# A change to a kernel

A Trainium2 kernel in raw Bass. Each change is traced through the code before it is run; then its result is given, and at the end why.

## The reference

~~~python
import numpy as np
import jax
import jax.numpy as jnp
def _softmax(x, axis=-1):
    return jax.nn.softmax(x, axis=axis)
def _gelu(x):
    return jax.nn.gelu(x, approximate=True)
def _silu(x):
    return jax.nn.silu(x)
def _sigmoid(x):
    return jax.nn.sigmoid(x)
def _layernorm(x, axis=-1, eps=1e-05):
    m = jnp.mean(x, axis=axis, keepdims=True)
    v = jnp.var(x, axis=axis, keepdims=True)
    return (x - m) / jnp.sqrt(v + eps)
def _scatter_add(tgt, idx, src, axis=0):
    return tgt.at[idx].add(src)
def _segment_sum(src, seg, n):
    return jax.ops.segment_sum(src, seg, n)
kernel_name = 'mk_adj_resnorm_d1_adj_r2_f619af'
def setup_inputs(seed: int=0):
    np.random.seed(seed)
    _w = jnp.asarray
    def _rec_inputs():
        import jax
        import jax.numpy as jnp
        _gk = jax.random.key(seed)
        x = -0.0002928 + 1 * jax.random.normal(jax.random.fold_in(_gk, 1), (8, 1024, 128), jnp.float32)
        _w = (1.0 + jnp.arange(1024, dtype=jnp.float32)) ** (-0.5)
        _w = _w / _w.mean()
        _pij = jnp.clip(0.015625 * _w[:, None] * _w[None, :], 0.0, 1.0)
        _a = jax.random.uniform(jax.random.fold_in(_gk, 2), (8, 1024, 1024)) < _pij
        adj = _a.astype(jnp.int32)
        return (x, adj)
    x, adj = _rec_inputs()
    def _L0_gnn_setup():
        import jax, jax.numpy as jnp
        import numpy as np
        B, N, D_IN, D_OUT, R = (8, 1024, 128, 128, 4)
        key = jax.random.key(seed)
        k1, k2, k3, k4 = jax.random.split(key, 4)
        x = jax.random.normal(k1, (B, N, D_IN), dtype=jnp.float32)
        adj = jnp.zeros((1,), dtype=jnp.float32)
        relation = jax.random.randint(k2, (B, N, N), 0, R + 1, dtype=jnp.int32)
        weight = jax.random.normal(k3, (R, D_IN, D_OUT), dtype=jnp.float32) * 0.05
        bias = jax.random.normal(k4, (D_OUT,), dtype=jnp.float32) * 0.05
        return {'x': x, 'adj': adj, 'relation': relation, 'weight': weight, 'bias': bias}
    _L0_gnn_all = _L0_gnn_setup()
    _L0_gnn_in = {k: v for k, v in _L0_gnn_all.items() if k in ('adj', 'weight', 'bias')}
    del _L0_gnn_all
    return {'x': x, 'adj': adj, 'L0_gnn_adj': _L0_gnn_in['adj'], 'L0_gnn_weight': _L0_gnn_in['weight'], 'L0_gnn_bias': _L0_gnn_in['bias']}
def reference(x, adj, L0_gnn_adj, L0_gnn_weight, L0_gnn_bias):
    import jax
    import jax.numpy as jnp
    def _L0_gnn_ref(x, adj, relation, weight, bias):
        import jax, jax.numpy as jnp
        import numpy as np
        B, N, D_IN, D_OUT, R = (8, 1024, 128, 128, 4)
        rel_ids = jnp.arange(1, weight.shape[0] + 1, dtype=relation.dtype)
        masks = (relation[None] == rel_ids[:, None, None, None]).astype(x.dtype)
        h = jnp.einsum('rbnm,bmd->rbnd', masks, x)
        y = jnp.einsum('rbnd,rdo->bno', h, weight)
        return y + bias
    x = _layernorm(x + _L0_gnn_ref(x, L0_gnn_adj, adj, L0_gnn_weight, L0_gnn_bias), axis=-1)
    return x
_drawn_inputs = setup_inputs
def setup_inputs(seed=0):
    import zlib
    import numpy as np
    out = dict(_drawn_inputs(seed))
    spreads = {}
    factors = {}
    for name, (base, spread) in spreads.items():
        noise = np.random.default_rng([zlib.crc32(name.encode()), seed]).standard_normal(out[name].shape)
        drawn = base * np.exp(spread * noise) if base else spread * noise
        out[name] = jnp.asarray(drawn.astype(out[name].dtype))
    for name, factor in factors.items():
        out[name] = (out[name] * factor).astype(out[name].dtype)
    return out
~~~

## The kernel

This version passes the check below.

~~~python
import concourse.bass as bass
from concourse import mybir
from contextlib import ExitStack
Q = 4
LANES = 32
WORD = 2
HALVES = 2
PARTS = 3
SHARP = 20.0
def relational_layer(nc, x, adj, weight, bias, out):
    fp32, bf16, fp16 = mybir.dt.float32, mybir.dt.bfloat16, mybir.dt.float16
    i32, u32 = mybir.dt.int32, mybir.dt.uint32
    ALU, ACT, AX = mybir.AluOpType, mybir.ActivationFunctionType, mybir.AxisListType
    B, N, D = x.shape
    R = weight.shape[0]
    P = Q * LANES
    MQ = N // Q
    J = MQ // (WORD * LANES)
    TILES = J * WORD
    ROWS = N // HALVES
    G = ROWS // LANES
    PIECES = 2
    GP = G // PIECES
    NADJ = 4
    EPS = 1e-5
    CHUNKS = HALVES * B
    x_q = x.rearrange("b (q j k e) d -> b q k j (e d)", q=Q, j=J, k=LANES, e=WORD)
    out_q = out.rearrange("b (q j k e) d -> b q k j (e d)", q=Q, j=J, k=LANES, e=WORD)
    adj_q = adj.rearrange("b (h t k e) (q m) -> b h q e k t m", h=HALVES, k=LANES, e=WORD, q=Q)
    ctx = ExitStack()
    with ctx:
        def sb(name, shape, dt):
            return ctx.enter_context(nc.sbuf_tensor(name, shape, dt))
        def pb(name, shape, dt):
            return ctx.enter_context(nc.psum_tensor(name, shape, dt))
        def sem(name):
            return ctx.enter_context(nc.semaphore(name))
        adj_sb = sb("adj_sb", [P, NADJ, G, MQ], i32)
        mask = sb("mask", [P, 2, G, MQ], fp16)
        maskT = sb("maskT", [P, 2, G, J, LANES, WORD], fp16)
        x_sb = sb("x_sb", [P, 2, J, WORD * D], fp32)
        x_rest = sb("x_rest", [P, TILES * D], fp32)
        x_part = sb("x_part", [P, 2, PARTS, TILES, D], bf16)
        x_bias = sb("x_bias", [P, 2, TILES, D], fp32)
        h_sb = sb("h_sb", [P, 2, TILES, P], fp32)
        h_all = sb("h_all", [P, R, TILES, P], fp32)
        w_sb = sb("w_sb", [P, R, D], fp32)
        bias_sb = sb("bias_sb", [P, D], fp32)
        s_sb = sb("s_sb", [P, 2, TILES, D], fp32)
        stats = sb("stats", [P, 2, TILES, 6], fp32)
        small = sb("small", [P, 8, TILES], fp32)
        power = sb("power", [P, TILES], fp32)
        quarter = sb("quarter", [P, TILES], fp32)
        scale = sb("scale", [P, 2, TILES], fp32)
        shift = sb("shift", [P, 2, TILES], fp32)
        out_sb = sb("out_sb", [P, 2, TILES, D], fp32)
        sums = sb("sums", [P, 2, HALVES * PIECES], fp32)
        most = sb("most", [P, HALVES * PIECES], fp32)
        most_1 = sb("most_1", [P, 1], fp32)
        above = sb("above", [P, 1], fp32)
        scratch = sb("scratch", [P, 1], fp32)
        ones = sb("ones", [P, 1], fp32)
        flag = sb("flag", [1, 1], i32)
        minus_sharp = sb("minus_sharp", [P, 1], fp32)
        h_ps = pb("h_ps", [P, 2 * HALVES, ROWS], fp32)
        y_ps = pb("y_ps", [P, 2, TILES, D], fp32)
        const_loaded = sem("const_loaded")
        const_set = sem("const_set")
        x_loaded = [sem(f"x_loaded{s}") for s in range(2)]
        adj_loaded = [sem(f"adj_loaded{s}") for s in range(NADJ)]
        masked = sem("masked")
        tallied = sem("tallied")
        transposed = sem("transposed")
        x_split = sem("x_split")
        split_step = sem("split_step")
        biased = sem("biased")
        multiplied = sem("multiplied")
        h_copied = sem("h_copied")
        projected = sem("projected")
        added = sem("added")
        statistics = sem("statistics")
        scaled = sem("scaled")
        scale_step = sem("scale_step")
        normed = sem("normed")
        stored = [sem(f"stored{s}") for s in range(2)]
        flag_step = sem("flag_step")
        flag_counted = sem("flag_counted")
        flag_ready = sem("flag_ready")
        g_loaded = sem("g_loaded")
        g_split = sem("g_split")
        g_split_step = sem("g_split_step")
        g_masked = sem("g_masked")
        g_transposed = sem("g_transposed")
        g_multiplied = sem("g_multiplied")
        g_h_copied = sem("g_h_copied")
        g_projected = sem("g_projected")
        g_added = sem("g_added")
        g_statistics = sem("g_statistics")
        g_scaled = sem("g_scaled")
        g_scale_step = sem("g_scale_step")
        g_normed = sem("g_normed")
        g_stored = sem("g_stored")
        def load_adj(eng, b, hf, slot, quadrants, done):
            for q in quadrants:
                for e in range(WORD):
                    eng.dma_start(adj_sb[q * LANES:(q + 1) * LANES, slot].rearrange("p (t e) m -> p e t m", e=WORD)[:, e],
                                  adj_q[b, hf, q, e]).then_inc(done, 16)
        def load_x(eng, b, slot, done):
            for q in range(Q):
                eng.dma_start(x_sb[q * LANES:(q + 1) * LANES, slot], x_q[b, q]).then_inc(done, 16)
        def store(eng, b, slot, done):
            for q in range(Q):
                eng.dma_start(out_q[b, q], out_sb[q * LANES:(q + 1) * LANES, slot]
                              .rearrange("p (j e) d -> p j (e d)", j=J)).then_inc(done, 16)
        def split_x(pool, slot, step, step_base, split_done, bias_done):
            xs = x_sb[:, slot].rearrange("p j (e d) -> p (j e d)", e=WORD)
            xt = x_sb[:, slot].rearrange("p j (e d) -> p (j e) d", e=WORD)
            part = [x_part[:, slot, n].rearrange("p t d -> p (t d)") for n in range(PARTS)]
            nc.gpsimd.tensor_tensor(scratch[:, :], ones[:, :], ones[:, :], ALU.mult)
            nc.gpsimd.tensor_copy(part[0], xs).then_inc(step, 1)
            pool.wait_ge(step, step_base + 1)
            nc.gpsimd.tensor_tensor(x_rest[:, :], xs, part[0], ALU.subtract).then_inc(step, 1)
            pool.wait_ge(step, step_base + 2)
            nc.gpsimd.tensor_tensor(scratch[:, :], ones[:, :], ones[:, :], ALU.mult)
            nc.gpsimd.tensor_copy(part[1], x_rest[:, :]).then_inc(step, 1)
            pool.wait_ge(step, step_base + 3)
            nc.gpsimd.tensor_tensor(part[2], x_rest[:, :], part[1], ALU.subtract).then_inc(split_done, 1)
            nc.gpsimd.tensor_tensor(x_bias[:, slot], xt, bias_sb[:, :].unsqueeze(1).to_broadcast([P, TILES, D]),
                                    ALU.add).then_inc(bias_done, 1)
        def row_scales(pool, slot, step, base, done):
            st = stats[:, slot]
            even, odd, m2_even, m2_odd = st[:, :, 1], st[:, :, 4], st[:, :, 2], st[:, :, 5]
            a = [small[:, n] for n in range(8)]
            nc.gpsimd.tensor_tensor(a[0], even, odd, ALU.add)
            nc.gpsimd.tensor_tensor(a[1], even, odd, ALU.subtract)
            nc.gpsimd.tensor_tensor(a[2], m2_even, m2_odd, ALU.add).then_inc(step, 1)
            pool.wait_ge(step, base + 1)
            nc.gpsimd.tensor_tensor(a[3], a[1], a[1], ALU.mult)
            nc.gpsimd.tensor_scalar(a[4], a[2], 1.0 / D, EPS, ALU.mult, ALU.add).then_inc(step, 1)
            pool.wait_ge(step, base + 2)
            nc.gpsimd.tensor_tensor(a[5], a[3], quarter[:, :], ALU.mult).then_inc(step, 1)
            pool.wait_ge(step, base + 3)
            nc.gpsimd.tensor_tensor(a[6], a[4], a[5], ALU.add).then_inc(step, 1)
            pool.wait_ge(step, base + 4)
            nc.gpsimd.tensor_tensor(scale[:, slot], a[6], power[:, :], ALU.pow)
            nc.gpsimd.tensor_scalar(a[7], a[0], -0.5, 0.0, ALU.mult, ALU.add).then_inc(step, 1)
            pool.wait_ge(step, base + 5)
            nc.gpsimd.tensor_tensor(shift[:, slot], a[7], scale[:, slot], ALU.mult).then_inc(done, 1)
        def add_and_measure(dve, slot, add_done, add_count, stat_done):
            nc.vector.tensor_tensor(s_sb[:, slot], y_ps[:, slot], x_bias[:, slot], ALU.add).then_inc(add_done, 1)
            dve.wait_ge(add_done, add_count)
            for t in range(TILES):
                last = nc.vector.bn_stats(stats[:, slot, t, :], s_sb[:, slot, t, :])
            last.then_inc(stat_done, 1)
        def normalize(slot, done):
            for t in range(TILES):
                last = nc.vector.tensor_scalar(out_sb[:, slot, t, :], s_sb[:, slot, t, :], scale[:, slot, t:t + 1],
                                               shift[:, slot, t:t + 1], ALU.mult, ALU.add)
            last.then_inc(done, 1)
        def transpose_blocks(src, dst):
            return nc.vector.transpose(dst.rearrange("p g j i e -> p (g j i e)").bitcast(u32),
                                       src.rearrange("p g m -> p (g m)").bitcast(u32))
        def neighbour_products(hf, bank, slot):
            for j in range(J):
                for e in range(WORD):
                    for part in range(PARTS):
                        step = (j * WORD + e) * PARTS + part
                        last = nc.tensor.matmul(h_ps[:, bank], x_part[:, slot, part, j * WORD + e, :],
                                                maskT[:, hf, :, j, :, e],
                                                start=(step == 0), stop=(step == TILES * PARTS - 1))
            return last
        def by_tile(h, hf):
            quarters = slice(hf * Q // HALVES * LANES, (hf + 1) * Q // HALVES * LANES)
            return h[:, :, quarters].rearrange("p t (q k) -> p q t k", k=LANES)
        def by_half(h):
            return h.rearrange("p (q t k) -> p q t k", q=Q // HALVES, k=LANES)
        def project(h_of, slot, relations):
            for j in range(J):
                for e in range(WORD):
                    for r in range(relations):
                        last = nc.tensor.matmul(y_ps[:, slot, j * WORD + e, :], h_of(r)[:, j * WORD + e], w_sb[:, r, :],
                                                start=(r == 0), stop=(r == relations - 1))
            return last
        def over_batches(eng, step):
            def pair(u):
                for slot in range(2):
                    step(u, slot)
            pair(0)
            with eng.Fori(1, B // 2 - 1) as u:
                pair(u)
            pair(B // 2 - 1)
        def reached(n, least):
            return n >= least if type(n) is int else True
        def within(n, end):
            return n < end if type(n) is int else True
        def load_ahead(eng, u, slot, hf, quadrants):
            b = 2 * u + slot
            c = HALVES * b + hf
            if not within(c + 3, CHUNKS):
                return
            if reached(c, 1):
                eng.wait_ge(masked, PIECES * c)
            load_adj(eng, b + 1 + hf, 1 - hf, (HALVES * slot + hf + 3) % NADJ, quadrants,
                     adj_loaded[(HALVES * slot + hf + 3) % NADJ])
        block = ctx.enter_context(nc.Block())
        @block.sync
        def _(sp):
            load_x(sp, 0, 0, x_loaded[0])
            for c in range(3):
                load_adj(sp, c // HALVES, c % HALVES, c, (0, 1), adj_loaded[c])
                if c == 0:
                    sp.dma_start(w_sb[:, :, :], weight.rearrange("r d o -> d r o")).then_inc(const_loaded, 16)
                    sp.dma_start(bias_sb[:, :], bias.unsqueeze(0).to_broadcast([P, D])).then_inc(const_loaded, 16)
                    load_x(sp, 1, 1, x_loaded[1])
            def step(u, slot):
                b = 2 * u + slot
                for hf in range(HALVES):
                    load_ahead(sp, u, slot, hf, (0, 1))
                if within(b + 2, B):
                    sp.wait_ge(x_split, b + 1)
                    sp.wait_ge(biased, b + 1)
                    load_x(sp, b + 2, slot, x_loaded[slot])
                if reached(b, 2):
                    sp.wait_ge(normed, b - 1)
                    store(sp, b - 2, slot, stored[slot])
            over_batches(sp, step)
            for b in (B - 2, B - 1):
                sp.wait_ge(normed, b + 1)
                store(sp, b, b % 2, stored[b % 2])
            for slot in range(2):
                sp.wait_ge(stored[slot], 16 * Q * B // 2)
            sp.wait_ge(flag_ready, 1)
            again = sp.value_load(flag[0:1, 0:1], min_val=0, max_val=P)
            with sp.If(again > 0):
                sp.sem_inc(g_stored, 16 * Q)
                with sp.Fori(0, B) as b:
                    sp.wait_ge(g_stored, 16 * Q * (b + 1))
                    load_x(sp, b, 0, g_loaded)
                    for hf in range(HALVES):
                        load_adj(sp, b, hf, hf, range(Q), g_loaded)
                    sp.wait_ge(g_normed, b + 1)
                    store(sp, b, 0, g_stored)
                sp.wait_ge(g_stored, 16 * Q * (B + 1))
            sp.end_ifs()
        @block.gpsimd
        def _(pool):
            nc.gpsimd.memset(power[:, :], -0.5)
            nc.gpsimd.memset(quarter[:, :], 0.25)
            nc.gpsimd.memset(ones[:, :], 1.0)
            nc.gpsimd.memset(minus_sharp[:, :], -SHARP).then_inc(const_set, 1)
            pool.wait_ge(const_set, 1)
            pool.wait_ge(const_loaded, 32)
            def split(u, slot):
                b = 2 * u + slot
                pool.wait_ge(x_loaded[slot], 16 * Q * (u + 1))
                if reached(b, 2):
                    pool.wait_ge(multiplied, HALVES * (b - 1))
                    pool.wait_ge(added, b - 1)
                split_x(pool, slot, split_step, 3 * b, x_split, biased)
            def scales(b, slot):
                pool.wait_ge(statistics, b + 1)
                if reached(b, 2):
                    pool.wait_ge(normed, b - 1)
                row_scales(pool, slot, scale_step, 5 * b, scaled)
            def step(u, slot):
                b = 2 * u + slot
                if within(b + 1, B):
                    split(u + slot, 1 - slot)
                if reached(b, 1):
                    scales(b - 1, 1 - slot)
            split(0, 0)
            over_batches(pool, step)
            scales(B - 1, 1)
            pool.wait_ge(flag_ready, 1)
            again = pool.value_load(flag[0:1, 0:1], min_val=0, max_val=P)
            with pool.If(again > 0):
                with pool.Fori(0, B) as b:
                    pool.wait_ge(g_loaded, 16 * Q * (1 + WORD * HALVES) * (b + 1))
                    split_x(pool, 0, g_split_step, 3 * b, g_split, g_split)
                    pool.wait_ge(g_statistics, b + 1)
                    row_scales(pool, 0, g_scale_step, 5 * b, g_scaled)
            pool.end_ifs()
        @block.scalar
        def _(act):
            for c in range(3):
                load_adj(act, c // HALVES, c % HALVES, c, (2, 3), adj_loaded[c])
            act.wait_ge(const_set, 1)
            def copy_h(b, slot, hf):
                act.wait_ge(multiplied, HALVES * b + hf + 1)
                if reached(b, 2):
                    act.wait_ge(projected, b - 1)
                nc.scalar.copy(by_tile(h_sb[:, slot], hf), by_half(h_ps[:, HALVES * slot + hf])).then_inc(h_copied, 1)
            def step(u, slot):
                b = 2 * u + slot
                for hf in range(HALVES):
                    c = HALVES * b + hf
                    load_ahead(act, u, slot, hf, (2, 3))
                    s = HALVES * slot + hf
                    act.wait_ge(adj_loaded[s], 16 * Q * WORD * (u + 1))
                    if reached(c, 2):
                        act.wait_ge(transposed, PIECES * (c - 1))
                    if reached(b, 2):
                        act.wait_ge(tallied, b - 1)
                    for pc in range(PIECES):
                        g = slice(pc * GP, (pc + 1) * GP)
                        nc.scalar.activation(mask[:, hf, g].rearrange("p g m -> p (g m)"),
                                             adj_sb[:, s, g].rearrange("p g m -> p (g m)"), ACT.Exp,
                                             scale=SHARP, bias=minus_sharp[:, 0:1],
                                             accum_out=sums[:, slot, hf * PIECES + pc:hf * PIECES + pc + 1]
                                             ).then_inc(masked, 1)
                    if hf == 1:
                        copy_h(b, slot, 0)
                    elif reached(b, 1):
                        copy_h(b - 1, 1 - slot, 1)
            over_batches(act, step)
            copy_h(B - 1, 1, 1)
            act.wait_ge(flag_ready, 1)
            again = act.value_load(flag[0:1, 0:1], min_val=0, max_val=P)
            with act.If(again > 0):
                with act.Fori(0, B) as b:
                    with act.Fori(0, R) as r:
                        for hf in range(HALVES):
                            act.wait_ge(g_multiplied, HALVES * R * b + HALVES * r + hf + 1)
                            nc.scalar.copy(by_tile(h_all[:, r], hf), by_half(h_ps[:, hf])).then_inc(g_h_copied, 1)
            act.end_ifs()
        @block.vector
        def _(dve):
            nc.vector.memset(most[:, :], 0.0).then_inc(flag_step, 1)
            dve.wait_ge(flag_step, 1)
            def measure(b, slot):
                dve.wait_ge(projected, b + 1)
                dve.wait_ge(biased, b + 1)
                if reached(b, 2):
                    dve.wait_ge(normed, b - 1)
                    dve.wait_ge(scaled, b - 1)
                add_and_measure(dve, slot, added, b + 1, statistics)
            def finish(b, slot, u):
                dve.wait_ge(scaled, b + 1)
                if reached(u, 1):
                    dve.wait_ge(stored[slot], 16 * Q * u)
                normalize(slot, normed)
            def step(u, slot):
                b = 2 * u + slot
                for hf in range(HALVES):
                    c = HALVES * b + hf
                    if reached(c, 2):
                        dve.wait_ge(multiplied, c - 1)
                    for pc in range(PIECES):
                        dve.wait_ge(masked, PIECES * c + pc + 1)
                        g = slice(pc * GP, (pc + 1) * GP)
                        transpose_blocks(mask[:, hf, g], maskT[:, hf, g]).then_inc(transposed, 1)
                    if hf == 0 and reached(b, 2):
                        finish(b - 2, slot, u - 1)
                if reached(b, 1):
                    measure(b - 1, 1 - slot)
                    dve.wait_ge(tallied, b)
                nc.vector.tensor_tensor(most[:, :], most[:, :], sums[:, slot], ALU.max).then_inc(tallied, 1)
            over_batches(dve, step)
            dve.wait_ge(tallied, B)
            nc.vector.reduce_max(most_1[:, :], most[:, :], AX.X).then_inc(flag_step, 1)
            dve.wait_ge(flag_step, 2)
            nc.vector.tensor_scalar(above[:, :], most_1[:, :], GP * MQ + 0.5, None, ALU.is_gt).then_inc(flag_step, 1)
            finish(B - 2, 0, B // 2 - 1)
            measure(B - 1, 1)
            dve.wait_ge(flag_counted, 1)
            nc.vector.tensor_copy(flag[:, :], h_ps[0:1, 0, 0:1]).then_inc(flag_ready, 1)
            finish(B - 1, 1, B // 2 - 1)
            dve.wait_ge(flag_ready, 1)
            again = dve.value_load(flag[0:1, 0:1], min_val=0, max_val=P)
            with dve.If(again > 0):
                with dve.Fori(0, B) as b:
                    dve.wait_ge(g_loaded, 16 * Q * (1 + WORD * HALVES) * (b + 1))
                    for r in range(R):
                        for hf in range(HALVES):
                            k = HALVES * r + hf
                            if k >= 2:
                                dve.wait_ge(g_transposed, HALVES * R * b + k - 1)
                            nc.vector.tensor_scalar(mask[:, hf].rearrange("p g m -> p (g m)"),
                                                    adj_sb[:, hf].rearrange("p g m -> p (g m)"),
                                                    float(r + 1), None, ALU.is_equal).then_inc(g_masked, 1)
                            dve.wait_ge(g_masked, HALVES * R * b + k + 1)
                            if k >= 2:
                                dve.wait_ge(g_multiplied, HALVES * R * b + k - 1)
                            transpose_blocks(mask[:, hf], maskT[:, hf]).then_inc(g_transposed, 1)
                    dve.wait_ge(g_projected, b + 1)
                    dve.wait_ge(g_split, 2 * (b + 1))
                    add_and_measure(dve, 0, g_added, b + 1, g_statistics)
                    dve.wait_ge(g_scaled, b + 1)
                    normalize(0, g_normed)
            dve.end_ifs()
        @block.tensor
        def _(pe):
            def step(u, slot):
                b = 2 * u + slot
                for hf in range(HALVES):
                    c = HALVES * b + hf
                    pe.wait_ge(x_split, b + 1)
                    pe.wait_ge(transposed, PIECES * (c + 1))
                    if reached(c, 4):
                        pe.wait_ge(h_copied, c - 3)
                    neighbour_products(hf, HALVES * slot + hf, slot).then_inc(multiplied, 1)
                    if hf == 0 and reached(b, 1):
                        finish(b - 1, 1 - slot)
            def finish(b, slot):
                pe.wait_ge(h_copied, HALVES * (b + 1))
                if reached(b, 2):
                    pe.wait_ge(added, b - 1)
                project(lambda r: h_sb[:, slot], slot, 1).then_inc(projected, 1)
            pe.wait_ge(const_loaded, 32)
            over_batches(pe, step)
            finish(B - 1, 1)
            pe.wait_ge(flag_step, 3)
            pe.wait_ge(h_copied, CHUNKS)
            nc.tensor.matmul(h_ps[0:1, 0, 0:1], above[:, 0:1], ones[:, 0:1], start=True, stop=True).then_inc(flag_counted, 1)
            pe.wait_ge(flag_ready, 1)
            again = pe.value_load(flag[0:1, 0:1], min_val=0, max_val=P)
            with pe.If(again > 0):
                with pe.Fori(0, B) as b:
                    with pe.Fori(0, R) as r:
                        for hf in range(HALVES):
                            pe.wait_ge(g_split, 2 * (b + 1))
                            pe.wait_ge(g_transposed, HALVES * R * b + HALVES * r + hf + 1)
                            neighbour_products(hf, hf, 0).then_inc(g_multiplied, 1)
                            pe.wait_ge(g_h_copied, HALVES * R * b + HALVES * r + hf + 1)
                            pe.wait_ge(flag_ready, 1)
                    project(lambda r: h_all[:, r], 0, R).then_inc(g_projected, 1)
            pe.end_ifs()
_INS = ['x', 'adj', 'L0_gnn_weight', 'L0_gnn_bias']
def kernel(**inputs):
    import numpy as _np
    import concourse.bacc as _bacc
    from concourse import mybir as _mybir
    from concourse.bass_utils import run_bass_kernel_spmd as _run
    nc = _bacc.Bacc("TRN2", target_bir_lowering=False, num_devices=1)
    arrays, args = {}, []
    for name in _INS:
        a = _np.ascontiguousarray(inputs[name])
        arrays[f"in_{name}_dram"] = a
        args.append(nc.dram_tensor(f"in_{name}_dram", a.shape, _mybir.dt.from_np(a.dtype), kind="ExternalInput").ap())
    x = inputs['x']
    out = nc.dram_tensor("out_0_dram", x.shape, _mybir.dt.from_np(_np.dtype(x.dtype)), kind="ExternalOutput").ap()
    relational_layer(nc, *args, out)
    r = _run(nc, [arrays], core_ids=[0])
    return r.results[0]["out_0_dram"]
~~~

## The check

Each version is built for the chip and then run in the instruction-level simulator with its race detector on. The run must end, and the outputs must be finite and agree with the reference within bounds. A version can fail by a data race, a semaphore race, a deadlock, NaN or inf, wrong values, a read of memory that it has not written, or a refusal by the build. The simulator fills memory that was never written with NaN and refuses most reads of bytes that still belong to an earlier tile.

## Change 1, to the kernel above

~~~diff
--- before.py
+++ after.py
@@ -3,12 +3,13 @@
 from contextlib import ExitStack
 Q = 4
 LANES = 32
-WORD = 2
+WORD = 4
 HALVES = 2
 PARTS = 3
-SHARP = 20.0
+ONE_BITS = 0x38
+OTHER_BITS = 0xFFFFFFFF ^ (ONE_BITS * 0x01010101)
 def relational_layer(nc, x, adj, weight, bias, out):
-    fp32, bf16, fp16 = mybir.dt.float32, mybir.dt.bfloat16, mybir.dt.float16
+    fp32, bf16, fp8 = mybir.dt.float32, mybir.dt.bfloat16, mybir.dt.float8e4
     i32, u32 = mybir.dt.int32, mybir.dt.uint32
     ALU, ACT, AX = mybir.AluOpType, mybir.ActivationFunctionType, mybir.AxisListType
     B, N, D = x.shape
@@ -24,9 +25,9 @@
     NADJ = 4
     EPS = 1e-5
     CHUNKS = HALVES * B
-    x_q = x.rearrange("b (q j k e) d -> b q k j (e d)", q=Q, j=J, k=LANES, e=WORD)
-    out_q = out.rearrange("b (q j k e) d -> b q k j (e d)", q=Q, j=J, k=LANES, e=WORD)
-    adj_q = adj.rearrange("b (h t k e) (q m) -> b h q e k t m", h=HALVES, k=LANES, e=WORD, q=Q)
+    x_p = x.rearrange("b (p t) d -> b p (t d)", p=P)
+    out_p = out.rearrange("b (p t) d -> b p (t d)", p=P)
+    adj_q = adj.rearrange("b (h g i) (q m) -> b h q i g m", h=HALVES, i=LANES, q=Q)
     ctx = ExitStack()
     with ctx:
         def sb(name, shape, dt):
@@ -36,9 +37,9 @@
         def sem(name):
             return ctx.enter_context(nc.semaphore(name))
         adj_sb = sb("adj_sb", [P, NADJ, G, MQ], i32)
-        mask = sb("mask", [P, 2, G, MQ], fp16)
-        maskT = sb("maskT", [P, 2, G, J, LANES, WORD], fp16)
-        x_sb = sb("x_sb", [P, 2, J, WORD * D], fp32)
+        mask = sb("mask", [P, 2, G, MQ], fp8)
+        maskT = sb("maskT", [P, 2, G, J, LANES, WORD], fp8)
+        x_sb = sb("x_sb", [P, 2, TILES, D], fp32)
         x_rest = sb("x_rest", [P, TILES * D], fp32)
         x_part = sb("x_part", [P, 2, PARTS, TILES, D], bf16)
         x_bias = sb("x_bias", [P, 2, TILES, D], fp32)
@@ -54,14 +55,12 @@
         scale = sb("scale", [P, 2, TILES], fp32)
         shift = sb("shift", [P, 2, TILES], fp32)
         out_sb = sb("out_sb", [P, 2, TILES, D], fp32)
-        sums = sb("sums", [P, 2, HALVES * PIECES], fp32)
-        most = sb("most", [P, HALVES * PIECES], fp32)
-        most_1 = sb("most_1", [P, 1], fp32)
+        seen = sb("seen", [P, GP * MQ // WORD], u32)
+        seen_1 = sb("seen_1", [P, 2], u32)
         above = sb("above", [P, 1], fp32)
         scratch = sb("scratch", [P, 1], fp32)
         ones = sb("ones", [P, 1], fp32)
         flag = sb("flag", [1, 1], i32)
-        minus_sharp = sb("minus_sharp", [P, 1], fp32)
         h_ps = pb("h_ps", [P, 2 * HALVES, ROWS], fp32)
         y_ps = pb("y_ps", [P, 2, TILES, D], fp32)
         const_loaded = sem("const_loaded")
@@ -69,10 +68,12 @@
         x_loaded = [sem(f"x_loaded{s}") for s in range(2)]
         adj_loaded = [sem(f"adj_loaded{s}") for s in range(NADJ)]
         masked = sem("masked")
-        tallied = sem("tallied")
+        collected = sem("collected")
+        coarse = sem("coarse")
+        rest_made = sem("rest_made")
+        middle = sem("middle")
         transposed = sem("transposed")
         x_split = sem("x_split")
-        split_step = sem("split_step")
         biased = sem("biased")
         multiplied = sem("multiplied")
         h_copied = sem("h_copied")
@@ -88,7 +89,9 @@
         flag_ready = sem("flag_ready")
         g_loaded = sem("g_loaded")
         g_split = sem("g_split")
-        g_split_step = sem("g_split_step")
+        g_coarse = sem("g_coarse")
+        g_rest_made = sem("g_rest_made")
+        g_middle = sem("g_middle")
         g_masked = sem("g_masked")
         g_transposed = sem("g_transposed")
         g_multiplied = sem("g_multiplied")
@@ -102,31 +105,26 @@
         g_stored = sem("g_stored")
         def load_adj(eng, b, hf, slot, quadrants, done):
             for q in quadrants:
-                for e in range(WORD):
-                    eng.dma_start(adj_sb[q * LANES:(q + 1) * LANES, slot].rearrange("p (t e) m -> p e t m", e=WORD)[:, e],
-                                  adj_q[b, hf, q, e]).then_inc(done, 16)
+                eng.dma_start(adj_sb[q * LANES:(q + 1) * LANES, slot], adj_q[b, hf, q]).then_inc(done, 16)
         def load_x(eng, b, slot, done):
-            for q in range(Q):
-                eng.dma_start(x_sb[q * LANES:(q + 1) * LANES, slot], x_q[b, q]).then_inc(done, 16)
+            eng.dma_start(flat(x_sb[:, slot]), x_p[b]).then_inc(done, 16)
         def store(eng, b, slot, done):
-            for q in range(Q):
-                eng.dma_start(out_q[b, q], out_sb[q * LANES:(q + 1) * LANES, slot]
-                              .rearrange("p (j e) d -> p j (e d)", j=J)).then_inc(done, 16)
-        def split_x(pool, slot, step, step_base, split_done, bias_done):
-            xs = x_sb[:, slot].rearrange("p j (e d) -> p (j e d)", e=WORD)
-            xt = x_sb[:, slot].rearrange("p j (e d) -> p (j e) d", e=WORD)
-            part = [x_part[:, slot, n].rearrange("p t d -> p (t d)") for n in range(PARTS)]
-            nc.gpsimd.tensor_tensor(scratch[:, :], ones[:, :], ones[:, :], ALU.mult)
-            nc.gpsimd.tensor_copy(part[0], xs).then_inc(step, 1)
-            pool.wait_ge(step, step_base + 1)
-            nc.gpsimd.tensor_tensor(x_rest[:, :], xs, part[0], ALU.subtract).then_inc(step, 1)
-            pool.wait_ge(step, step_base + 2)
-            nc.gpsimd.tensor_tensor(scratch[:, :], ones[:, :], ones[:, :], ALU.mult)
-            nc.gpsimd.tensor_copy(part[1], x_rest[:, :]).then_inc(step, 1)
-            pool.wait_ge(step, step_base + 3)
-            nc.gpsimd.tensor_tensor(part[2], x_rest[:, :], part[1], ALU.subtract).then_inc(split_done, 1)
-            nc.gpsimd.tensor_tensor(x_bias[:, slot], xt, bias_sb[:, :].unsqueeze(1).to_broadcast([P, TILES, D]),
-                                    ALU.add).then_inc(bias_done, 1)
+            eng.dma_start(out_p[b], flat(out_sb[:, slot])).then_inc(done, 16)
+        def flat(tiles):
+            return tiles.rearrange("p t d -> p (t d)")
+        def round_coarse(slot, done):
+            nc.vector.tensor_copy(flat(x_part[:, slot, 0]), flat(x_sb[:, slot])).then_inc(done, 1)
+        def take_rest(slot, done):
+            nc.gpsimd.tensor_tensor(x_rest[:, :], flat(x_sb[:, slot]), flat(x_part[:, slot, 0]),
+                                    ALU.subtract).then_inc(done, 1)
+        def round_middle(slot, done):
+            nc.vector.tensor_copy(flat(x_part[:, slot, 1]), x_rest[:, :]).then_inc(done, 1)
+        def take_fine(slot, done):
+            nc.gpsimd.tensor_tensor(flat(x_part[:, slot, 2]), x_rest[:, :], flat(x_part[:, slot, 1]),
+                                    ALU.subtract).then_inc(done, 1)
+        def add_bias(slot, done):
+            nc.gpsimd.tensor_tensor(x_bias[:, slot], x_sb[:, slot],
+                                    bias_sb[:, :].unsqueeze(1).to_broadcast([P, TILES, D]), ALU.add).then_inc(done, 1)
         def row_scales(pool, slot, step, base, done):
             st = stats[:, slot]
             even, odd, m2_even, m2_odd = st[:, :, 1], st[:, :, 4], st[:, :, 2], st[:, :, 5]
@@ -157,29 +155,30 @@
                 last = nc.vector.tensor_scalar(out_sb[:, slot, t, :], s_sb[:, slot, t, :], scale[:, slot, t:t + 1],
                                                shift[:, slot, t:t + 1], ALU.mult, ALU.add)
             last.then_inc(done, 1)
+        def words(values):
+            return values.rearrange("p g m -> p (g m)").bitcast(u32)
         def transpose_blocks(src, dst):
-            return nc.vector.transpose(dst.rearrange("p g j i e -> p (g j i e)").bitcast(u32),
-                                       src.rearrange("p g m -> p (g m)").bitcast(u32))
+            blocks = words(src).rearrange("p (g k j) -> p g j k", k=LANES, j=J)
+            return nc.vector.transpose(dst.rearrange("p g j i e -> p (g j i e)").bitcast(u32), blocks)
         def neighbour_products(hf, bank, slot):
-            for j in range(J):
-                for e in range(WORD):
-                    for part in range(PARTS):
-                        step = (j * WORD + e) * PARTS + part
-                        last = nc.tensor.matmul(h_ps[:, bank], x_part[:, slot, part, j * WORD + e, :],
-                                                maskT[:, hf, :, j, :, e],
-                                                start=(step == 0), stop=(step == TILES * PARTS - 1))
+            nc.tensor.matmul(h_ps[:, bank, 0:1], x_part[:, slot, 0, 0, :], x_part[:, slot, 0, 0, 0:1],
+                             start=True, stop=True)
+            for t in range(TILES):
+                for part in range(PARTS):
+                    step = t * PARTS + part
+                    last = nc.tensor.matmul(h_ps[:, bank], x_part[:, slot, part, t, :],
+                                            maskT[:, hf, :, t // WORD, :, t % WORD],
+                                            start=(step == 0), stop=(step == TILES * PARTS - 1))
             return last
-        def by_tile(h, hf):
-            quarters = slice(hf * Q // HALVES * LANES, (hf + 1) * Q // HALVES * LANES)
-            return h[:, :, quarters].rearrange("p t (q k) -> p q t k", k=LANES)
-        def by_half(h):
-            return h.rearrange("p (q t k) -> p q t k", q=Q // HALVES, k=LANES)
+        def copy_chunk(h, hf, bank):
+            half = slice(hf * P // HALVES, (hf + 1) * P // HALVES)
+            return nc.scalar.copy(h[:, :, half].rearrange("d t p -> d p t"),
+                                  h_ps[:, bank].rearrange("d (p t) -> d p t", t=TILES))
         def project(h_of, slot, relations):
-            for j in range(J):
-                for e in range(WORD):
-                    for r in range(relations):
-                        last = nc.tensor.matmul(y_ps[:, slot, j * WORD + e, :], h_of(r)[:, j * WORD + e], w_sb[:, r, :],
-                                                start=(r == 0), stop=(r == relations - 1))
+            for t in range(TILES):
+                for r in range(relations):
+                    last = nc.tensor.matmul(y_ps[:, slot, t, :], h_of(r)[:, t], w_sb[:, r, :],
+                                            start=(r == 0), stop=(r == relations - 1))
             return last
         def over_batches(eng, step):
             def pair(u):
@@ -217,7 +216,7 @@
                 for hf in range(HALVES):
                     load_ahead(sp, u, slot, hf, (0, 1))
                 if within(b + 2, B):
-                    sp.wait_ge(x_split, b + 1)
+                    sp.wait_ge(rest_made, b + 1)
                     sp.wait_ge(biased, b + 1)
                     load_x(sp, b + 2, slot, x_loaded[slot])
                 if reached(b, 2):
@@ -228,35 +227,38 @@
                 sp.wait_ge(normed, b + 1)
                 store(sp, b, b % 2, stored[b % 2])
             for slot in range(2):
-                sp.wait_ge(stored[slot], 16 * Q * B // 2)
+                sp.wait_ge(stored[slot], 16 * B // 2)
             sp.wait_ge(flag_ready, 1)
             again = sp.value_load(flag[0:1, 0:1], min_val=0, max_val=P)
             with sp.If(again > 0):
-                sp.sem_inc(g_stored, 16 * Q)
+                sp.sem_inc(g_stored, 16)
                 with sp.Fori(0, B) as b:
-                    sp.wait_ge(g_stored, 16 * Q * (b + 1))
+                    sp.wait_ge(g_stored, 16 * (b + 1))
                     load_x(sp, b, 0, g_loaded)
                     for hf in range(HALVES):
                         load_adj(sp, b, hf, hf, range(Q), g_loaded)
                     sp.wait_ge(g_normed, b + 1)
                     store(sp, b, 0, g_stored)
-                sp.wait_ge(g_stored, 16 * Q * (B + 1))
+                sp.wait_ge(g_stored, 16 * (B + 1))
             sp.end_ifs()
         @block.gpsimd
         def _(pool):
             nc.gpsimd.memset(power[:, :], -0.5)
             nc.gpsimd.memset(quarter[:, :], 0.25)
-            nc.gpsimd.memset(ones[:, :], 1.0)
-            nc.gpsimd.memset(minus_sharp[:, :], -SHARP).then_inc(const_set, 1)
+            nc.gpsimd.memset(ones[:, :], 1.0).then_inc(const_set, 1)
             pool.wait_ge(const_set, 1)
             pool.wait_ge(const_loaded, 32)
             def split(u, slot):
                 b = 2 * u + slot
-                pool.wait_ge(x_loaded[slot], 16 * Q * (u + 1))
-                if reached(b, 2):
-                    pool.wait_ge(multiplied, HALVES * (b - 1))
+                pool.wait_ge(coarse, b + 1)
+                if reached(b, 1):
+                    pool.wait_ge(x_split, b)
+                take_rest(slot, rest_made)
+                if reached(b, 2):
                     pool.wait_ge(added, b - 1)
-                split_x(pool, slot, split_step, 3 * b, x_split, biased)
+                add_bias(slot, biased)
+                pool.wait_ge(middle, b + 1)
+                take_fine(slot, x_split)
             def scales(b, slot):
                 pool.wait_ge(statistics, b + 1)
                 if reached(b, 2):
@@ -275,8 +277,12 @@
             again = pool.value_load(flag[0:1, 0:1], min_val=0, max_val=P)
             with pool.If(again > 0):
                 with pool.Fori(0, B) as b:
-                    pool.wait_ge(g_loaded, 16 * Q * (1 + WORD * HALVES) * (b + 1))
-                    split_x(pool, 0, g_split_step, 3 * b, g_split, g_split)
+                    pool.wait_ge(g_loaded, 16 * (1 + Q * HALVES) * (b + 1))
+                    pool.wait_ge(g_coarse, b + 1)
+                    take_rest(0, g_rest_made)
+                    add_bias(0, g_split)
+                    pool.wait_ge(g_middle, b + 1)
+                    take_fine(0, g_split)
                     pool.wait_ge(g_statistics, b + 1)
                     row_scales(pool, 0, g_scale_step, 5 * b, g_scaled)
             pool.end_ifs()
@@ -284,30 +290,26 @@
         def _(act):
             for c in range(3):
                 load_adj(act, c // HALVES, c % HALVES, c, (2, 3), adj_loaded[c])
-            act.wait_ge(const_set, 1)
             def copy_h(b, slot, hf):
                 act.wait_ge(multiplied, HALVES * b + hf + 1)
                 if reached(b, 2):
                     act.wait_ge(projected, b - 1)
-                nc.scalar.copy(by_tile(h_sb[:, slot], hf), by_half(h_ps[:, HALVES * slot + hf])).then_inc(h_copied, 1)
+                copy_chunk(h_sb[:, slot], hf, HALVES * slot + hf).then_inc(h_copied, 1)
             def step(u, slot):
                 b = 2 * u + slot
                 for hf in range(HALVES):
                     c = HALVES * b + hf
-                    load_ahead(act, u, slot, hf, (2, 3))
                     s = HALVES * slot + hf
-                    act.wait_ge(adj_loaded[s], 16 * Q * WORD * (u + 1))
+                    act.wait_ge(adj_loaded[s], 16 * Q * (u + 1))
                     if reached(c, 2):
                         act.wait_ge(transposed, PIECES * (c - 1))
-                    if reached(b, 2):
-                        act.wait_ge(tallied, b - 1)
+                        act.wait_ge(collected, PIECES * (c - 1))
+                    load_ahead(act, u, slot, hf, (2, 3))
                     for pc in range(PIECES):
                         g = slice(pc * GP, (pc + 1) * GP)
                         nc.scalar.activation(mask[:, hf, g].rearrange("p g m -> p (g m)"),
-                                             adj_sb[:, s, g].rearrange("p g m -> p (g m)"), ACT.Exp,
-                                             scale=SHARP, bias=minus_sharp[:, 0:1],
-                                             accum_out=sums[:, slot, hf * PIECES + pc:hf * PIECES + pc + 1]
-                                             ).then_inc(masked, 1)
+                                             adj_sb[:, s, g].rearrange("p g m -> p (g m)"), ACT.Copy,
+                                             saturate=False).then_inc(masked, 1)
                     if hf == 1:
                         copy_h(b, slot, 0)
                     elif reached(b, 1):
@@ -321,12 +323,20 @@
                     with act.Fori(0, R) as r:
                         for hf in range(HALVES):
                             act.wait_ge(g_multiplied, HALVES * R * b + HALVES * r + hf + 1)
-                            nc.scalar.copy(by_tile(h_all[:, r], hf), by_half(h_ps[:, hf])).then_inc(g_h_copied, 1)
+                            copy_chunk(h_all[:, r], hf, hf).then_inc(g_h_copied, 1)
             act.end_ifs()
         @block.vector
         def _(dve):
-            nc.vector.memset(most[:, :], 0.0).then_inc(flag_step, 1)
-            dve.wait_ge(flag_step, 1)
+            nc.vector.memset(seen[:, :], 0).then_inc(collected, 1)
+            def coarse_part(u, slot):
+                b = 2 * u + slot
+                dve.wait_ge(x_loaded[slot], 16 * (u + 1))
+                if reached(b, 2):
+                    dve.wait_ge(multiplied, HALVES * (b - 1))
+                round_coarse(slot, coarse)
+            def middle_part(b, slot):
+                dve.wait_ge(rest_made, b + 1)
+                round_middle(slot, middle)
             def measure(b, slot):
                 dve.wait_ge(projected, b + 1)
                 dve.wait_ge(biased, b + 1)
@@ -337,7 +347,7 @@
             def finish(b, slot, u):
                 dve.wait_ge(scaled, b + 1)
                 if reached(u, 1):
-                    dve.wait_ge(stored[slot], 16 * Q * u)
+                    dve.wait_ge(stored[slot], 16 * u)
                 normalize(slot, normed)
             def step(u, slot):
                 b = 2 * u + slot
@@ -349,17 +359,26 @@
                         dve.wait_ge(masked, PIECES * c + pc + 1)
                         g = slice(pc * GP, (pc + 1) * GP)
                         transpose_blocks(mask[:, hf, g], maskT[:, hf, g]).then_inc(transposed, 1)
+                        dve.wait_ge(collected, PIECES * c + pc + 1)
+                        nc.vector.tensor_tensor(seen[:, :], seen[:, :], words(mask[:, hf, g]),
+                                                ALU.bitwise_or).then_inc(collected, 1)
+                    if hf == 0 and within(b + 1, B):
+                        coarse_part(u + slot, 1 - slot)
                     if hf == 0 and reached(b, 2):
                         finish(b - 2, slot, u - 1)
                 if reached(b, 1):
                     measure(b - 1, 1 - slot)
-                    dve.wait_ge(tallied, b)
-                nc.vector.tensor_tensor(most[:, :], most[:, :], sums[:, slot], ALU.max).then_inc(tallied, 1)
+                if within(b + 1, B):
+                    middle_part(b + 1, 1 - slot)
+            coarse_part(0, 0)
+            middle_part(0, 0)
             over_batches(dve, step)
-            dve.wait_ge(tallied, B)
-            nc.vector.reduce_max(most_1[:, :], most[:, :], AX.X).then_inc(flag_step, 1)
+            dve.wait_ge(collected, PIECES * CHUNKS + 1)
+            nc.vector.tensor_reduce(seen_1[:, 0:1], seen[:, :], AX.X, ALU.bitwise_or).then_inc(flag_step, 1)
+            dve.wait_ge(flag_step, 1)
+            nc.vector.tensor_scalar(seen_1[:, 1:2], seen_1[:, 0:1], OTHER_BITS, None, ALU.bitwise_and).then_inc(flag_step, 1)
             dve.wait_ge(flag_step, 2)
-            nc.vector.tensor_scalar(above[:, :], most_1[:, :], GP * MQ + 0.5, None, ALU.is_gt).then_inc(flag_step, 1)
+            nc.vector.tensor_scalar(above[:, :], seen_1[:, 1:2], 0.0, None, ALU.not_equal).then_inc(flag_step, 1)
             finish(B - 2, 0, B // 2 - 1)
             measure(B - 1, 1)
             dve.wait_ge(flag_counted, 1)
@@ -369,15 +388,19 @@
             again = dve.value_load(flag[0:1, 0:1], min_val=0, max_val=P)
             with dve.If(again > 0):
                 with dve.Fori(0, B) as b:
-                    dve.wait_ge(g_loaded, 16 * Q * (1 + WORD * HALVES) * (b + 1))
+                    dve.wait_ge(g_loaded, 16 * (1 + Q * HALVES) * (b + 1))
+                    round_coarse(0, g_coarse)
+                    dve.wait_ge(g_rest_made, b + 1)
+                    round_middle(0, g_middle)
                     for r in range(R):
                         for hf in range(HALVES):
                             k = HALVES * r + hf
                             if k >= 2:
                                 dve.wait_ge(g_transposed, HALVES * R * b + k - 1)
+                                nc.vector.memset(scratch[:, :], 0.0)
                             nc.vector.tensor_scalar(mask[:, hf].rearrange("p g m -> p (g m)"),
                                                     adj_sb[:, hf].rearrange("p g m -> p (g m)"),
-                                                    float(r + 1), None, ALU.is_equal).then_inc(g_masked, 1)
+                                                    float(r + 1), None, ALU.is_equal, saturate=False).then_inc(g_masked, 1)
                             dve.wait_ge(g_masked, HALVES * R * b + k + 1)
                             if k >= 2:
                                 dve.wait_ge(g_multiplied, HALVES * R * b + k - 1)
~~~

### Trace

1. Hunks in order.
- Constants: WORD 4, so MQ=256, J=256/(4·32)=2, TILES=8, ROWS=512, G=16, GP=8, PIECES=2.
- Views: `x_p`, `out_p`, `adj_q` change node order.
- Buffers: `mask`, `maskT` become fp8; `x_sb` is [P,2,TILES,D]; `seen`, `seen_1` replace `sums`, `most`, `most_1`; `minus_sharp` goes.
- Semaphores: `collected`, `coarse`, `rest_made`, `middle` and `g_` twins arrive; `tallied`, `split_step` go.
- Helpers: x and store become one DMA each; the split is shared by VectorE and GpSimd; transpose source is strided; a one-column matmul precedes each chunk; `copy_chunk` replaces two views.
- Sync: counts lose the factor Q; the x reload waits `rest_made`.
- GpSimd: new order of split.
- Scalar: Copy instead of Exp; waits on `transposed` and `collected`; `load_ahead` moves below them.
- Vector: `seen` OR per piece, coarse and middle rounding, new flag computation; the general path follows suit.

2. Does the node order agree? Node of x at partition p, tile t is 8p+t. A mask word for quarter q, index 2k+j, byte e holds node 256q+4(2k+j)+e = 8(32q+k)+(4j+e), that is p=32q+k, t=4j+e. `blocks` reads `p (g k j) -> p g j k`, 8·32·2=512 words, and each 32x32 block puts k on partitions and i on columns. `maskT[:, hf, :, t // WORD, :, t % WORD]` gives 16·32=512 columns in order g·32+i, the row order of the half. `copy_chunk` splits 512 as 64·8 into `h[:, :, half]`. Projection tile t then yields node 8p+t, matching `x_bias` and `out_p`. The order is consistent.

3. Are the values right? adj is 0 or 1; fp8e4 1.0 is 0x38, so OTHER_BITS is 0xC7C7C7C7 and the AND of 0x38383838 is 0. Logical ops take raw bits in the Trainium skill's raw-bit mode, immediates included. `above` is then 0 and the flag 0. Were the immediate rounded, the flag would merely send the run through the general path.

4. Load counts. Each adj slot gets two DMAs from each of two queues, 4·16=64=16·Q per use; `16 * Q * (u + 1)` fits. x has one DMA per use: 16(u+1). `stored` ends at 16·4=64, which is `16 * B // 2`. Matched.

5. Split chain: is `x_rest` overwritten early? `take_rest(b)` waits `x_split` ≥ b, so the preceding `take_fine` is complete, and that waited `middle`, so `round_middle` had read it. `x_part` slot reuse: `coarse_part` for b waits `multiplied` ≥ 2(b-1), covering both chunks of b-2; `round_middle` and `take_fine` follow transitively. The x reload waits `rest_made` ≥ b+1, which follows `coarse`, and `biased` for the other reader. Closed by those waits.

6. Can it deadlock? At VectorE step b, `middle_part(b+1)` needs `rest_made` b+2. GpSimd's step b starts `split(b+1)`, whose `take_rest` needs only `coarse` b+2 (given at VectorE step b, hf 0) and `x_split` b+1 (from step b-1). Its later wait `added` ≥ b is met by `measure(b-1)`, placed before `middle_part`. `finish(b-2)` needs `scaled` b-1, from GpSimd step b-1, itself needing `middle` b+1, issued at the end of VectorE step b-1. No cycle.

7. `collected`: the memset makes it 1, and chunk c, piece pc waits `PIECES * c + pc + 1` before adding 1. First trip: OR(0,0) waits 1 and gives 2; OR(0,1) waits 2 and gives 3. The end value is 33 = `PIECES * CHUNKS + 1`. VectorE's own use is exact.

8. ScalarE's use is different: `act.wait_ge(collected, PIECES * (c - 1))`. For c=2 it waits 2. Does 2 mean that both ORs of chunk 0 are done? No: memset plus OR(0,0) make 2, while OR(0,1) makes 3. The threshold lacks the memset's one. In general chunk c-2 ends at 1+2(c-1)=2c-1, but ScalarE waits 2c-2, so OR(c-2,1) is outside the wait.

9. What would it clash with? ScalarE at c=2, hf=0, writes `mask[:, 0, 0:8]` and then `mask[:, 0, 8:16]` with no wait between. OR(0,1) reads `words(mask[:, 0, 8:16])`. Same bytes, different engines.

10. Does another edge order them? `transposed` ≥ 2(c-1)=2 certifies transposes (0,0) and (0,1); OR(0,1) is issued after transpose (0,1), so this says nothing of it. `copy_h(0, 0, 0)`, before chunk 2 in ScalarE's stream, waits `multiplied` ≥ 1; that product waits `transposed` ≥ 2 and `x_split` ≥ 1, the latter fed by `middle_part(0, 0)`, ahead of the loop. `adj_loaded[2]` at c=2 comes from preloads. None follows OR(0,1).

11. Middle trip, c=7: ScalarE waits `collected` ≥ 12, and chunk 5's ORs reach 12 and 13. `copy_h` for chunk 5 waits `multiplied` ≥ 6, needing `transposed` ≥ 12 and `x_split` ≥ 3, both available before OR(5,1); its `projected` ≥ 1 is older. The adj load of chunk 7 was issued at step 4 after `masked`; Sync's preceding `normed` waits concern step 1 or earlier. Last trip, c=15: wait 28, ORs reach 28 and 29. The gap exists for every c ≥ 2.

12. Does timing hide it? The OR covers 512 words, and a product with 25 matmuls usually lies between, so bad values are unlikely. But engines synchronise only through semaphores, and no semaphore orders this read against the overwrite; a detector of unordered accesses needs no bad value.

13. Remaining places. The one-column matmul comes after the `h_copied` wait and is replaced by the next `start`; harmless. `ones` reaches TensorE after GpSimd's memset through `x_split`. `flag_step` sums to 3, as TensorE waits. ScalarE's dropped `const_set` wait guarded only `minus_sharp`. fp8 moving data beside bf16, the strided transpose source and an OR reduction are not ruled out by the Trainium skill, which does not say that the build rejects them.

14. Weighing: mapping, counts and liveness hold. The one definite fault is the `collected` threshold, one short because the memset also increments it; it leaves the second OR of chunk c-2 unordered with ScalarE's overwrite, first at chunk 2. A build refusal of a new operand form is a lesser possibility. The forecast is a data race on `mask`.

Verdict before the run: it fails with a data race (chance of passing: 7 in 100).

### Result

The version failed with a data race.

~~~text
RaceCondition: Single-core race (core 0)
WRITE(mask) without proper synchronization with prior op READ(mask) which is DVE instruction #7, but this WRITE is only synchronized with DVE instructions through #6.
Prior Instruction I-811 : DVE TensorTensor wait:S[collected]>=2 out=[dt.uint32@seen_set:[[512, 128], [1, 512]]] in=[dt.uint32@seen_set:[[512, 128], [1, 512]], dt.uint32@mask_set+512:[[2048, 128], [1, 512]]] op=AluOpType.bitwise_or  update:S[collected]++1
Current Instruction I-557 : ACT Activation out=[dt.float8e4@mask_set+2048:[[8192, 128], [1, 2048]]] in=[dt.int32@adj_sb_set+10240:[[16384, 128], [1, 2048]], 0, 1, 0] func=ActivationFunctionType.Copy  update:S[masked]++1
~~~

## Trying a fix

Step 8 found it: DVE instruction #7 is OR(0,1), I-811, which waits for `collected` 2 and reads `mask`. ACT's I-557 writes that piece at +2048 and is ordered only through #6. The repair must let ScalarE's threshold count the memset's increment as well.

~~~diff
--- before.py
+++ after.py
@@ -304,5 +304,5 @@
                     if reached(c, 2):
                         act.wait_ge(transposed, PIECES * (c - 1))
-                        act.wait_ge(collected, PIECES * (c - 1))
+                        act.wait_ge(collected, PIECES * (c - 1) + 1)
                     load_ahead(act, u, slot, hf, (2, 3))
                     for pc in range(PIECES):
~~~

Chunk c then waits for 2c-1, which only OR(c-2,1) supplies: 3 at c=2 and 29 at c=15. VectorE issues that OR before it needs anything of ScalarE's chunk c, so no cycle arises. The count of 33 at the end is untouched. The remaining risk is a fault that the early stop hid, perhaps in the fp8 words, the bitwise flag or the new node order; the counts and waits recounted there hold, so passing is likely. Chance of passing: 86 in 100.

The patched version stopped with an error in the simulator.

~~~text
NotImplementedError: TENSOR_REDUCE takes min, max, add, subtract, mult, abs_max or bitwise_xor, not bitwise_or
~~~

### A second try, on top of the first

The `mask` race no longer shows; the message is a fault that it hid. `nc.vector.tensor_reduce(seen_1[:, 0:1], seen[:, :], AX.X, ALU.bitwise_or)`, brought in by change 1 in place of `reduce_max`, asks for an operation outside the list printed: min, max, add, subtract, mult, abs_max or bitwise_xor. A repair that keeps a reduction has to find a stray bit in any of the 512 words with a listed operation. Max on raw words could lose it: 0x38383839 and 0x38383838 differ below fp32 precision. bitwise_xor lets equal stray words cancel. If the AND with `OTHER_BITS` comes first, word by word, a clean word is 0 and any other is positive, so max is nonzero exactly when a stray bit exists. The only other `bitwise_or` is the elementwise OR, which is no reduction and had already been executed when the race was reported.

~~~diff
--- before.py
+++ after.py
@@ -375,7 +375,7 @@
             over_batches(dve, step)
             dve.wait_ge(collected, PIECES * CHUNKS + 1)
-            nc.vector.tensor_reduce(seen_1[:, 0:1], seen[:, :], AX.X, ALU.bitwise_or).then_inc(flag_step, 1)
+            nc.vector.tensor_scalar(seen[:, :], seen[:, :], OTHER_BITS, None, ALU.bitwise_and).then_inc(flag_step, 1)
             dve.wait_ge(flag_step, 1)
-            nc.vector.tensor_scalar(seen_1[:, 1:2], seen_1[:, 0:1], OTHER_BITS, None, ALU.bitwise_and).then_inc(flag_step, 1)
+            nc.vector.tensor_reduce(seen_1[:, 1:2], seen[:, :], AX.X, ALU.max).then_inc(flag_step, 1)
             dve.wait_ge(flag_step, 2)
             nc.vector.tensor_scalar(above[:, :], seen_1[:, 1:2], 0.0, None, ALU.not_equal).then_inc(flag_step, 1)
~~~

The AND takes the first `flag_step` increment, the max reduction the second and the comparison the third, so TensorE's wait for 3 still fits, and each reader waits for its producer. With adj of 0 and 1 every word becomes 0 and the flag stays 0. Rounding a large unsigned word to fp32 cannot make it 0. The risks are how the simulator treats the uint32 immediate or a uint32 max, and values not yet compared; both look smaller than the chance of passing. Chance of passing: 84 in 100.

The patched version passed the check.

The check passes with both patches in place, which supports the new threshold and the AND before the max together; the patched version was not run on a chip. Both faults are cured and no needed overlap is given up. The AND now covers 512 words where it covered one. `seen_1[:, 0:1]` is left unused. The general path with a nonzero flag is not shown to have run.

## Why change 1 failed

Engines are ordered only through semaphores, and unsynced access to the same memory is a real hazard; the race message and the Trainium skill's big-picture page both rest on this. Unless another edge orders the last reader of the bytes before the overwrite, a threshold must therefore cover that reader, and it must count every increment that comes before the reader's own, the initialising one included.

Before the change, `transposed` covered the only readers of `mask`. `tallied` guarded `sums`, and the memset of `most` incremented `flag_step` instead, so `tallied` counted tallies from 0.

The second rule comes from the simulator's message: a tensor reduction has its own list of operations, and `bitwise_or` is not on it, although the elementwise OR runs.

On a chip the OR could miss another relation value and leave the flag at 0 (not run). With these inputs, old and new mask bytes hold only 0 or 0x38, so the masked test stays 0.

The trace in hindsight. The forecast was right about the first failure. Step 8 decided it, and steps 9 to 11 correctly excluded other edges.

A false detail, harmless: step 11 says the load of chunk 7 was "issued at step 4"; it is issued at c=4, which is batch step 2. Its "preceding `normed` waits" do not exist: in Sync's code that load precedes the first `normed` wait, at b=2.

The race hid a second fault, so step 14 was wrong to call the threshold "the one definite fault". Step 13 left the OR reduction open and step 14 called a build refusal of a new operand form a lesser possibility; the build accepted the reduction, and the simulator refused it once the race was gone. The patched version settles, in the build and the simulator only, step 13's doubt about fp8 beside bf16 and the strided transpose.

To carry over. When a wait on another engine is added for a semaphore that an initialising memset also increments, count that increment in the threshold, and check it at the first reuse of the buffer against the last reader. Check an operation against the list of the instruction that uses it: one that runs elementwise may be refused in a reduction.
